# A change to a kernel

A Trainium2 kernel in raw Bass. Each change is traced through the code before it is run; then its result is given, and at the end why.

## The inputs

From the reference program:

~~~python
kernel_name = 'mk_dlrm_tower_d1_rec_r8_9862b5'
~~~

The reference program's inputs, by name, type and shape:

~~~text
dense_ctx: float32 [2048, 16]
ids: int32 [2048, 27]
tbl_0: float32 [125000, 128]
tbl_1: float32 [12500, 128]
tbl_2: float32 [12500, 128]
tbl_3: float32 [1250, 128]
tbl_4: float32 [1000, 128]
tbl_5: float32 [1000, 128]
tbl_6: float32 [12500, 128]
tbl_7: float32 [1000, 128]
tbl_8: float32 [12500, 128]
tbl_9: float32 [12500, 128]
tbl_10: float32 [1250, 128]
tbl_11: float32 [1000, 128]
tbl_12: float32 [1250, 128]
tbl_13: float32 [1000, 128]
tbl_14: float32 [1250, 128]
tbl_15: float32 [12500, 128]
tbl_16: float32 [1000, 128]
tbl_17: float32 [12500, 128]
tbl_18: float32 [1000, 128]
tbl_19: float32 [1250, 128]
tbl_20: float32 [1250, 128]
tbl_21: float32 [1000, 128]
tbl_22: float32 [1000, 128]
tbl_23: float32 [1000, 128]
tbl_24: float32 [1250, 128]
tbl_25: float32 [1000, 128]
tbl_26: float32 [1000, 128]
W_top1: float32 [367, 512]
b_top1: float32 [512]
W_top2: float32 [512, 256]
b_top2: float32 [256]
W_top3: float32 [256, 1]
~~~

## The kernel

This version passes the check below.

~~~python
import concourse.bass as bass
from concourse import mybir
from contextlib import ExitStack
BATCH = 2048
FEATURES = 27
TABLE_ROWS = [125000, 12500, 12500, 1250, 1000, 1000, 12500, 1000, 12500, 12500, 1250, 1000, 1250, 1000, 1250, 12500,
              1000, 12500, 1000, 1250, 1250, 1000, 1000, 1000, 1250, 1000, 1000]
DIM = 128
DENSE = 16
HIDDEN1 = 512
HIDDEN2 = 256
P = 128
N_LOOKUP = 8
LOOKUP_ROWS = min(TABLE_ROWS)
LOOKUP = [f for f in range(FEATURES) if TABLE_ROWS[f] == LOOKUP_ROWS][:N_LOOKUP]
GATHER = [f for f in range(FEATURES) if f not in LOOKUP]
PART_ROWS = 8
LOOKUP_PARTS = LOOKUP_ROWS // PART_ROWS
ORDER = GATHER + LOOKUP
CHUNK = 256
N_CHUNKS = BATCH // CHUNK
GROUP = 4
LANE = CHUNK // GROUP
HALVES = CHUNK // P
COLS = GROUP * FEATURES
PAIRS = 2
PAIR_USED = GROUP // PAIRS * FEATURES
PAIR_COLS = 64
USED_COLS = PAIR_COLS + PAIR_USED
DIST = (FEATURES - 1) // 2
N_TILE = FEATURES // 3
PAIR_ROWS = N_TILE * DIST
DENSE_ROWS = (P - PAIR_ROWS, DENSE - (P - PAIR_ROWS), 0)
K_ROWS = tuple(PAIR_ROWS + d for d in DENSE_ROWS)
F_PER_SLOT = 4
SLOTS = [list(range(f, min(f + F_PER_SLOT, len(GATHER)))) for f in range(0, len(GATHER), F_PER_SLOT)]
N_GATHERS = HALVES * len(SLOTS)
T_PER_BANK = 4
N_GRAMS = LANE // T_PER_BANK
X_ROWS = FEATURES + DIST
UNIT_ROWS = 4
UNITS_PER_TABLE = PART_ROWS // UNIT_ROWS
N_UNITS = N_LOOKUP * UNITS_PER_TABLE
UNIT_RING = 4
LOOKUP_BANKS = 2
GATHER_BANKS = 2
STAGES = 4
FIRST_RATIO = 1.4
TABLES_AHEAD = 2
def first_order():
    order, gathers = [], 0
    for k in range(2 * N_LOOKUP):
        order.append((("lookup0", "lookup1")[k // N_LOOKUP], k % N_LOOKUP))
        while gathers < N_GATHERS and (gathers + 2) * FIRST_RATIO <= k + 1:
            order.append(("gather", gathers))
            gathers += 1
    return order + [("gather", k) for k in range(gathers, N_GATHERS)]
def step_order(with_gather, with_lookup):
    order = []
    gathers = iter(range(N_GATHERS))
    def gather():
        k = next(gathers, None)
        if with_gather and k is not None:
            order.append(("gather", k))
    for b in range(N_GRAMS):
        order.append(("gram", b))
        if b % 5 == 4:
            gather()
    mlp = {N_LOOKUP - 3: "layer1", N_LOOKUP - 2: "layer2", N_LOOKUP - 1: "layer3"}
    for k in range(N_LOOKUP):
        if with_lookup:
            order.append(("lookup", k))
        if k in mlp:
            order.append((mlp[k], 0))
        gather()
    return order
def dlrm_tower(nc, dense_t, ids, lookup_ids, tables, w1, b1, w2, b2, w3, y_out):
    fp32, fp32r, i32 = mybir.dt.float32, mybir.dt.float32r, mybir.dt.int32
    ALU, ACT = mybir.AluOpType, mybir.ActivationFunctionType
    o1_tiles, o2_tiles = HIDDEN1 // P, HIDDEN2 // P
    with ExitStack() as ctx:
        def sbuf(name, shape, dt=fp32):
            return ctx.enter_context(nc.sbuf_tensor(name, shape, dt))
        def psum(name):
            return ctx.enter_context(nc.psum_tensor(name, [P, 512], fp32))
        def semaphore(name):
            return ctx.enter_context(nc.semaphore(name))
        x_dram = nc.dram_tensor("gram_dram", [X_ROWS, FEATURES, GROUP, LANE], fp32, kind="Internal").ap()
        identity = sbuf("identity", [P, P])
        index = [sbuf(f"index{p}", [P, HALVES, FEATURES], i32) for p in range(2)]
        rows = [sbuf(f"rows{g}", [P, len(SLOTS[g]) * DIM]) for g in range(len(SLOTS))]
        table_hi = sbuf("table_hi", [LOOKUP_PARTS, N_LOOKUP, PART_ROWS, DIM], fp32r)
        table_lo = sbuf("table_lo", [LOOKUP_PARTS, N_LOOKUP, PART_ROWS, DIM], fp32r)
        row_number_int = sbuf("row_number_int", [P, PART_ROWS], i32)
        row_number = sbuf("row_number", [P, PART_ROWS])
        ids_all = sbuf("ids_all", [P, N_LOOKUP, CHUNK], i32)
        one_hot = [sbuf(f"one_hot{i}", [LOOKUP_PARTS, UNIT_ROWS, CHUNK], fp32r) for i in range(UNIT_RING)]
        emb = [sbuf(f"emb{p}", [P, LANE, PAIRS, PAIR_COLS]) for p in range(2)]
        gram = sbuf("gram", [P, PAIR_USED, LANE])
        z = sbuf("z", [P, 3, CHUNK])
        w1_sb = sbuf("w1_sb", [P, 3, HIDDEN1])
        w2_sb = sbuf("w2_sb", [P, o1_tiles, HIDDEN2])
        w3_sb = sbuf("w3_sb", [P, o2_tiles])
        b1_sb = sbuf("b1_sb", [P, o1_tiles])
        b2_sb = sbuf("b2_sb", [P, o2_tiles])
        h1 = sbuf("h1", [P, o1_tiles, CHUNK])
        h2 = sbuf("h2", [P, o2_tiles, CHUNK])
        y_sb = sbuf("y_sb", [1, CHUNK])
        gather_ps = [psum(f"gather_ps{i}") for i in range(GATHER_BANKS)]
        lookup_ps = [psum(f"lookup_ps{i}")[:, 0:CHUNK] for i in range(LOOKUP_BANKS)]
        gram_ps = [psum(f"gram_ps{i}") for i in range(2)]
        h1_ps = [psum(f"h1_ps{i}") for i in range(2)]
        h2_ps = h1_ps[1]
        y_ps = h1_ps[0][0:1, 0:CHUNK]
        weights_in = semaphore("weights_in")
        ident_zero = semaphore("ident_zero")
        consts_ready = semaphore("consts_ready")
        row_number_ready = semaphore("row_number_ready")
        stage_in = [semaphore(f"stage_in{i}") for i in range(STAGES)]
        table_hi_ready = semaphore("table_hi_ready")
        table_lo_ready = semaphore("table_lo_ready")
        pad_ready = semaphore("pad_ready")
        index_ready = [semaphore(f"index_ready{p}") for p in range(2)]
        rows_in = [semaphore(f"rows_in{g}") for g in range(len(SLOTS))]
        transposed = semaphore("transposed")
        gather_out = semaphore("gather_out")
        ids_ready = semaphore("ids_ready")
        unit_ready = semaphore("unit_ready")
        unit_free = semaphore("unit_free")
        lookup_out = semaphore("lookup_out")
        gram_full = semaphore("gram_full")
        gram_out_act = semaphore("gram_out_act")
        gram_out_dve = semaphore("gram_out_dve")
        x_written = semaphore("x_written")
        z_ready = semaphore("z_ready")
        l1_full = semaphore("l1_full")
        h1_ready = semaphore("h1_ready")
        l2_full = semaphore("l2_full")
        h2_ready = semaphore("h2_ready")
        l3_full = semaphore("l3_full")
        y_ready = semaphore("y_ready")
        y_stored = semaphore("y_stored")
        sp_passed = semaphore("sp_passed")
        pool_passed = semaphore("pool_passed")
        ROWS_FREE = len(SLOTS)
        GATHER_FREE = GATHER_BANKS
        LOOKUP_FREE = LOOKUP_BANKS
        GRAM_FREE = 2
        DMA_FREE = 16
        N_WEIGHTS = 7
        X_WRITES = 16 * 2 * GROUP
        Z_READS = 16 * 5
        def settle(engine):
            engine.sem_inc(sp_passed if engine is nc.sync else pool_passed, 1)
        def gram_block(q, b):
            return gram[64 * q:64 * q + PAIR_USED, :, b * T_PER_BANK:(b + 1) * T_PER_BANK]
        def gram_block_ps(q, b):
            src = gram_ps[b % 2][64 * q:64 * q + PAIR_USED, 0:T_PER_BANK * COLS]
            return src.rearrange("m (t c) -> m c t", c=COLS)[:, q * PAIR_USED:(q + 1) * PAIR_USED, :]
        def stage(i):
            flat = emb[1][:, :, :, :].rearrange("p t q c -> p (t q c)")
            return flat[0:LOOKUP_PARTS, i * PART_ROWS * DIM:(i + 1) * PART_ROWS * DIM]
        block = ctx.enter_context(nc.Block())
        @block.sync
        def _(sp):
            sp.sem_inc(x_written, DMA_FREE)
            sp.sem_inc(z_ready, DMA_FREE)
            sp.sem_inc(y_stored, DMA_FREE)
            def load_index(c, p):
                src = ids[bass.ds(c * CHUNK, CHUNK), :].rearrange("(h p) f -> p h f", p=P)
                sp.dma_start(index[p][:, :, :], src).then_inc(index_ready[p], 16)
            def load_ids(c):
                src = lookup_ids[:, bass.ds(c * CHUNK, CHUNK)]
                sp.dma_start(ids_all[:, :, :], src.partition_broadcast(P)).then_inc(ids_ready, 16)
            def load_table(k):
                src = tables[LOOKUP[k]].rearrange("(p r) d -> p (r d)", r=PART_ROWS)
                sp.dma_start(stage(k % STAGES), src).then_inc(stage_in[k % STAGES], 16)
            load_index(0, 0)
            load_ids(0)
            for k in range(STAGES):
                load_table(k)
            load_index(1, 1)
            for k in range(STAGES, N_LOOKUP):
                sp.wait_ge(table_hi_ready, k - STAGES + 1)
                sp.wait_ge(table_lo_ready, k - STAGES + 1)
                load_table(k)
            k0 = 0
            for k in range(3):
                sp.dma_start(w1_sb[0:K_ROWS[k], k, :], w1[k0:k0 + K_ROWS[k], :]).then_inc(weights_in, 16)
                k0 += K_ROWS[k]
            sp.dma_start(w2_sb[:, :, :], w2.rearrange("(k p) o -> p k o", p=P)).then_inc(weights_in, 16)
            sp.dma_start(w3_sb[:, :], w3).then_inc(weights_in, 16)
            sp.dma_start(b1_sb[:, :], b1).then_inc(weights_in, 16)
            sp.dma_start(b2_sb[:, :], b2).then_inc(weights_in, 16)
            sp.wait_ge(unit_ready, N_UNITS)
            load_ids(1)
            def step(c, p, prefetch):
                if prefetch:
                    sp.wait_ge(unit_ready, (c + 2) * N_UNITS)
                    settle(sp)
                    load_ids(c + 2)
                    sp.wait_ge(transposed, (c + 1) * N_GATHERS + ROWS_FREE)
                    settle(sp)
                    load_index(c + 2, p)
                sp.wait_ge(gram_out_act, (c + 1) * N_GRAMS + GRAM_FREE)
                sp.wait_ge(gram_out_dve, (c + 1) * N_GRAMS + GRAM_FREE)
                settle(sp)
                sp.wait_ge(z_ready, c * Z_READS + DMA_FREE)
                settle(sp)
                for s in range(GROUP):
                    r = 64 * (s // 2) + FEATURES * (s % 2)
                    cols = slice(FEATURES * (s % 2), FEATURES * (s % 2 + 1))
                    sp.dma_start(x_dram[0:FEATURES, :, s, :], gram[r:r + FEATURES, cols, :]
                                 ).then_inc(x_written, 16)
                    sp.dma_start(x_dram[FEATURES:X_ROWS, :, s, :], gram[r:r + DIST, cols, :]
                                 ).then_inc(x_written, 16)
                sp.wait_ge(l1_full, c + 1)
                sp.wait_ge(x_written, (c + 1) * X_WRITES + DMA_FREE)
                settle(sp)
                row = FEATURES * CHUNK
                for k in range(3):
                    n0 = k * N_TILE
                    src = bass.AP(x_dram.tensor, (n0 + 1) * row + n0 * CHUNK,
                                  [[row + CHUNK, N_TILE], [row, DIST], [1, CHUNK]])
                    sp.dma_start(z[0:PAIR_ROWS, k, :], src).then_inc(z_ready, 16)
                sp.dma_start(z[PAIR_ROWS:K_ROWS[0], 0, :],
                             dense_t[0:DENSE_ROWS[0], bass.ds(c * CHUNK, CHUNK)]).then_inc(z_ready, 16)
                sp.dma_start(z[PAIR_ROWS:K_ROWS[1], 1, :],
                             dense_t[DENSE_ROWS[0]:DENSE, bass.ds(c * CHUNK, CHUNK)]).then_inc(z_ready, 16)
                sp.wait_ge(y_ready, c + 2)
                settle(sp)
                sp.dma_start(y_out[bass.ds(c * CHUNK, CHUNK), :].rearrange("b o -> o b"),
                             y_sb[:, :]).then_inc(y_stored, 16)
            with sp.Fori(0, N_CHUNKS // 2 - 1) as i:
                step(i * 2, 0, True)
                step(i * 2 + 1, 1, True)
            step(N_CHUNKS - 2, 0, False)
            step(N_CHUNKS - 1, 1, False)
            sp.wait_ge(y_stored, 16 * N_CHUNKS + DMA_FREE)
        @block.gpsimd
        def _(pool):
            def gathers(c, p, use):
                pool.wait_ge(index_ready[p], (use + 1) * 16)
                settle(pool)
                for k in range(N_GATHERS):
                    h, g = divmod(k, len(SLOTS))
                    pool.wait_ge(transposed, c * N_GATHERS + k + 1)
                    settle(pool)
                    for j, n in enumerate(SLOTS[g]):
                        f = ORDER[n]
                        pool.indirect_dma_start(
                            rows[g][:, j * DIM:(j + 1) * DIM], None, tables[f],
                            bass.IndirectOffsetOnAxis(index[p][:, h, f:f + 1], 0)).then_inc(rows_in[g], 16)
            nc.gpsimd.iota(row_number_int[:, :], [[1, PART_ROWS]], base=0, channel_multiplier=PART_ROWS
                           ).then_inc(consts_ready, 1)
            nc.gpsimd.memset(identity[:, :], 0.0).then_inc(ident_zero, 1)
            pool.wait_ge(ident_zero, 1)
            nc.gpsimd.affine_select(out=identity[:, :], in_=identity[:, :], compare_op=ALU.not_equal, fill=1.0,
                                    base=0, pattern=[[-1, P]], channel_multiplier=1).then_inc(consts_ready, 1)
            with pool.Fori(0, N_CHUNKS // 2) as i:
                gathers(i * 2, 0, i)
                gathers(i * 2 + 1, 1, i)
        @block.tensor
        def _(pe):
            pe.sem_inc(transposed, ROWS_FREE)
            pe.sem_inc(unit_free, UNIT_RING)
            pe.sem_inc(l1_full, 1)
            def gather(c, k):
                g = k % len(SLOTS)
                pe.wait_ge(rows_in[g], (c * HALVES + k // len(SLOTS) + 1) * 16 * len(SLOTS[g]))
                pe.wait_ge(gather_out, c * N_GATHERS + k + 1)
                for j in range(len(SLOTS[g])):
                    last = nc.tensor.transpose(gather_ps[k % GATHER_BANKS][:, j * P:(j + 1) * P],
                                               rows[g][:, j * DIM:(j + 1) * DIM], identity[:, :])
                last.then_inc(transposed, 1)
            def lookup(c, k):
                pe.wait_ge(lookup_out, c * N_LOOKUP + k + 1)
                for u in range(UNITS_PER_TABLE):
                    unit = k * UNITS_PER_TABLE + u
                    pe.wait_ge(unit_ready, c * N_UNITS + unit + 1)
                    for r in range(UNIT_ROWS):
                        row = u * UNIT_ROWS + r
                        for table in (table_hi, table_lo):
                            last = nc.tensor.matmul(lookup_ps[k % LOOKUP_BANKS], table[:, k, row, :],
                                                    one_hot[unit % UNIT_RING][:, r, :],
                                                    start=(row == 0 and table is table_hi),
                                                    stop=(row == PART_ROWS - 1 and table is table_lo))
                    last.then_inc(unit_free, 1)
            def gram_bank(c, p, b):
                pe.wait_ge(gram_out_act, c * N_GRAMS + b + 1)
                pe.wait_ge(gram_out_dve, c * N_GRAMS + b + 1)
                for t in range(T_PER_BANK):
                    group = emb[p][:, b * T_PER_BANK + t, :, :]
                    last = nc.tensor.matmul(gram_ps[b % 2][0:USED_COLS, t * COLS:(t + 1) * COLS],
                                            group.rearrange("d q c -> d (q c)")[:, 0:USED_COLS],
                                            group[:, :, 0:PAIR_USED],
                                            start=True, stop=True)
                last.then_inc(gram_full, 1)
            def layer1(c):
                pe.wait_ge(z_ready, (c + 1) * Z_READS + DMA_FREE)
                pe.wait_ge(y_ready, c + 1)
                for o in range(o1_tiles):
                    for k in range(3):
                        last = nc.tensor.matmul(h1_ps[o // 2][:, (o % 2) * CHUNK:(o % 2 + 1) * CHUNK],
                                                w1_sb[0:K_ROWS[k], k, o * P:(o + 1) * P], z[0:K_ROWS[k], k, :],
                                                start=(k == 0), stop=(k == 2))
                last.then_inc(l1_full, 1)
            def layer2(c):
                pe.wait_ge(h1_ready, c + 1)
                for o in range(o2_tiles):
                    for k in range(o1_tiles):
                        last = nc.tensor.matmul(h2_ps[:, o * CHUNK:(o + 1) * CHUNK],
                                                w2_sb[:, k, o * P:(o + 1) * P], h1[:, k, :],
                                                start=(k == 0), stop=(k == o1_tiles - 1))
                last.then_inc(l2_full, 1)
            def layer3(c):
                pe.wait_ge(h2_ready, c + 1)
                for k in range(o2_tiles):
                    last = nc.tensor.matmul(y_ps, w3_sb[:, k:k + 1], h2[:, k, :],
                                            start=(k == 0), stop=(k == o2_tiles - 1))
                last.then_inc(l3_full, 1)
            def step(c, p, with_gather, with_lookup):
                pe.wait_ge(gather_out, (c + 1) * N_GATHERS + GATHER_FREE)
                pe.wait_ge(lookup_out, (c + 1) * N_LOOKUP + LOOKUP_FREE)
                for what, k in step_order(with_gather, with_lookup):
                    if what == "gram":
                        gram_bank(c, p, k)
                    elif what == "gather":
                        gather(c + 1, k)
                    elif what == "lookup":
                        lookup(c + 2, k)
                    elif what == "layer1":
                        layer1(c)
                    elif what == "layer2":
                        layer2(c)
                    else:
                        layer3(c)
            pe.wait_ge(consts_ready, 2)
            for what, k in first_order():
                if what == "gather":
                    gather(0, k)
                elif what == "lookup0":
                    pe.wait_ge(table_hi_ready, k + 1)
                    pe.wait_ge(table_lo_ready, k + 1)
                    lookup(0, k)
                else:
                    lookup(1, k)
            pe.wait_ge(pad_ready, 2)
            pe.wait_ge(weights_in, 16 * N_WEIGHTS)
            with pe.Fori(0, N_CHUNKS // 2 - 1) as i:
                step(i * 2, 0, True, True)
                step(i * 2 + 1, 1, True, True)
            step(N_CHUNKS - 2, 0, True, False)
            step(N_CHUNKS - 1, 1, False, False)
        @block.scalar
        def _(act):
            act.sem_inc(gather_out, GATHER_FREE)
            act.sem_inc(lookup_out, LOOKUP_FREE)
            act.sem_inc(gram_out_act, GRAM_FREE)
            act.sem_inc(y_ready, 1)
            def copy_gather(c, p, k):
                h, g = divmod(k, len(SLOTS))
                n0, n = SLOTS[g][0], len(SLOTS[g])
                act.wait_ge(transposed, c * N_GATHERS + k + 1 + ROWS_FREE)
                dst = emb[p][:, :, h, 0:PAIR_USED].rearrange("d t (s f) -> d f s t", f=FEATURES)
                nc.scalar.activation(dst[:, n0:n0 + n, :, :],
                                     gather_ps[k % GATHER_BANKS][:, 0:n * P].rearrange("d (f s t) -> d f s t", f=n, s=2),
                                     ACT.Copy).then_inc(gather_out, 1)
            def copy_lookup(c, p, k):
                act.wait_ge(unit_free, c * N_UNITS + (k + 1) * UNITS_PER_TABLE + UNIT_RING)
                dst = emb[p][:, :, :, 0:PAIR_USED].rearrange("d t q (s f) -> d f q s t", f=FEATURES)
                nc.scalar.activation(dst[:, len(GATHER) + k, :, :, :],
                                     lookup_ps[k % LOOKUP_BANKS].rearrange("d (q s t) -> d q s t", q=PAIRS, t=LANE),
                                     ACT.Copy).then_inc(lookup_out, 1)
            def relu1(c):
                act.wait_ge(l1_full, c + 2)
                for o in range(o1_tiles):
                    last = nc.scalar.activation(h1[:, o, :], h1_ps[o // 2][:, (o % 2) * CHUNK:(o % 2 + 1) * CHUNK],
                                                ACT.Relu, bias=b1_sb[:, o:o + 1])
                last.then_inc(h1_ready, 1)
            def relu2(c):
                act.wait_ge(l2_full, c + 1)
                for o in range(o2_tiles):
                    last = nc.scalar.activation(h2[:, o, :], h2_ps[:, o * CHUNK:(o + 1) * CHUNK],
                                                ACT.Relu, bias=b2_sb[:, o:o + 1])
                last.then_inc(h2_ready, 1)
            def copy_y(c):
                act.wait_ge(l3_full, c + 1)
                act.wait_ge(y_stored, c * 16 + DMA_FREE)
                nc.scalar.activation(y_sb[:, :], y_ps, ACT.Copy).then_inc(y_ready, 1)
            def step(c, p, with_gather, with_lookup):
                act.wait_ge(x_written, c * X_WRITES + DMA_FREE)
                for what, k in step_order(with_gather, with_lookup):
                    if what == "gram":
                        act.wait_ge(gram_full, c * N_GRAMS + k + 1)
                        nc.scalar.activation(gram_block(0, k), gram_block_ps(0, k), ACT.Copy
                                             ).then_inc(gram_out_act, 1)
                    elif what == "gather":
                        copy_gather(c + 1, 1 - p, k)
                    elif what == "lookup":
                        copy_lookup(c + 2, p, k)
                    elif what == "layer1":
                        relu1(c)
                    elif what == "layer2":
                        relu2(c)
                    else:
                        copy_y(c)
            def table_high(k):
                act.wait_ge(stage_in[k % STAGES], (k // STAGES + 1) * 16)
                nc.scalar.activation(table_hi[:, k, :, :].rearrange("p r d -> p (r d)"), stage(k % STAGES), ACT.Copy
                                     ).then_inc(table_hi_ready, 1)
            for what, k in first_order():
                if what == "gather":
                    copy_gather(0, 0, k)
                elif what == "lookup0":
                    for n in range(k + TABLES_AHEAD if k else 0, min(k + 1 + TABLES_AHEAD, N_LOOKUP)):
                        table_high(n)
                    copy_lookup(0, 0, k)
                else:
                    act.wait_ge(table_lo_ready, N_LOOKUP)
                    copy_lookup(1, 1, k)
            act.wait_ge(weights_in, 16 * N_WEIGHTS)
            with act.Fori(0, N_CHUNKS // 2 - 1) as i:
                step(i * 2, 0, True, True)
                step(i * 2 + 1, 1, True, True)
            step(N_CHUNKS - 2, 0, True, False)
            step(N_CHUNKS - 1, 1, False, False)
        @block.vector
        def _(dve):
            dve.sem_inc(gram_out_dve, GRAM_FREE)
            def unit(c, u):
                k, u0 = divmod(u, UNITS_PER_TABLE)
                dve.wait_ge(unit_free, c * N_UNITS + u + 1)
                for r in range(UNIT_ROWS):
                    row = u0 * UNIT_ROWS + r
                    last = nc.vector.tensor_scalar(one_hot[u % UNIT_RING][:, r, :], ids_all[0:LOOKUP_PARTS, k, :],
                                                   row_number[0:LOOKUP_PARTS, row:row + 1], None, ALU.is_equal)
                last.then_inc(unit_ready, 1)
            nc.vector.memset(emb[0][:, :, :, PAIR_USED:], 0.0).then_inc(pad_ready, 1)
            dve.wait_ge(consts_ready, 1)
            nc.vector.tensor_copy(row_number[:, :], row_number_int[:, :]).then_inc(row_number_ready, 1)
            dve.wait_ge(row_number_ready, 1)
            dve.wait_ge(ids_ready, 16)
            for k in range(N_LOOKUP):
                dve.wait_ge(table_hi_ready, k + 1)
                nc.vector.tensor_tensor(table_lo[:, k, :, :].rearrange("p r d -> p (r d)"), stage(k % STAGES),
                                        table_hi[:, k, :, :].rearrange("p r d -> p (r d)").bitcast(fp32),
                                        ALU.subtract).then_inc(table_lo_ready, 1)
                for u in range(UNITS_PER_TABLE):
                    unit(0, k * UNITS_PER_TABLE + u)
            dve.wait_ge(table_lo_ready, N_LOOKUP)
            nc.vector.memset(emb[1][:, :, :, PAIR_USED:], 0.0).then_inc(pad_ready, 1)
            dve.wait_ge(ids_ready, 2 * 16)
            for u in range(N_UNITS):
                unit(1, u)
            def step(c, with_lookup):
                dve.wait_ge(x_written, c * X_WRITES + DMA_FREE)
                for b in range(N_GRAMS):
                    dve.wait_ge(gram_full, c * N_GRAMS + b + 1)
                    nc.vector.tensor_copy(gram_block(1, b), gram_block_ps(1, b)).then_inc(gram_out_dve, 1)
                    if with_lookup and b >= N_GRAMS - UNIT_RING:
                        if b == N_GRAMS - UNIT_RING:
                            dve.wait_ge(ids_ready, (c + 3) * 16)
                        unit(c + 2, b - (N_GRAMS - UNIT_RING))
                if with_lookup:
                    for u in range(UNIT_RING, N_UNITS):
                        unit(c + 2, u)
            with dve.Fori(0, N_CHUNKS // 2 - 1) as i:
                step(i * 2, True)
                step(i * 2 + 1, True)
            step(N_CHUNKS - 2, False)
            step(N_CHUNKS - 1, False)
def layer1_row_order():
    order, dense = [], FEATURES * (FEATURES - 1) // 2
    for k in range(3):
        for n in range(k * N_TILE, (k + 1) * N_TILE):
            for distance in range(1, DIST + 1):
                m = (n + distance) % FEATURES
                hi, lo = max(ORDER[n], ORDER[m]), min(ORDER[n], ORDER[m])
                order.append(hi * (hi - 1) // 2 + lo)
        order += list(range(dense, dense + DENSE_ROWS[k]))
        dense += DENSE_ROWS[k]
    return order
def kernel(**inputs):
    import numpy as np
    import concourse.bacc as bacc
    from concourse.bass_utils import run_bass_kernel_spmd
    def columns(v):
        return np.ascontiguousarray(np.asarray(v).reshape(-1, P).T)
    nc = bacc.Bacc("TRN2", target_bir_lowering=False, num_devices=1)
    arrays = {
        "dense_t": np.ascontiguousarray(np.asarray(inputs["dense_ctx"]).T),
        "ids": np.asarray(inputs["ids"]),
        "lookup_ids": np.ascontiguousarray(np.asarray(inputs["ids"]).T[LOOKUP]),
        "w1": np.ascontiguousarray(np.asarray(inputs["W_top1"])[layer1_row_order()]),
        "b1": columns(inputs["b_top1"]),
        "w2": np.asarray(inputs["W_top2"]),
        "b2": columns(inputs["b_top2"]),
        "w3": columns(inputs["W_top3"]),
    }
    for f in range(FEATURES):
        arrays[f"tbl_{f}"] = np.asarray(inputs[f"tbl_{f}"])
    aps = {k: nc.dram_tensor(k, v.shape, mybir.dt.from_np(v.dtype), kind="ExternalInput").ap()
           for k, v in arrays.items()}
    y = nc.dram_tensor("y", (BATCH, 1), mybir.dt.float32, kind="ExternalOutput").ap()
    dlrm_tower(nc, aps["dense_t"], aps["ids"], aps["lookup_ids"], [aps[f"tbl_{f}"] for f in range(FEATURES)],
               aps["w1"], aps["b1"], aps["w2"], aps["b2"], aps["w3"], y)
    result = run_bass_kernel_spmd(nc, [arrays], core_ids=[0])
    return result.results[0]["y"]
~~~

## The check

Each version is built for the chip and then run in the instruction-level simulator with its race detector on. The run must end, and the outputs must be finite and agree with the reference within bounds. A version can fail by a data race, a semaphore race, a deadlock, NaN or inf, wrong values, a read of memory that it has not written, or a refusal by the build. The simulator fills memory that was never written with NaN and refuses most reads of bytes that still belong to an earlier tile. The race detector takes semaphore waits and drains, with what follows from them, as order. Queue order serves between TensorE's matmuls and transposes, except in the row-tile case below; on another engine it does not order a compute instruction's write after an earlier compute instruction's read, whatever the distance. It also counts as data races, when nothing orders them, two engines on one PSUM bank and 32-partition quadrant, reads included; two matmuls from different row tiles of one tiling mode into one bank and quadrant; and two Pool instructions in which different Q7 cores both read or both write the same 16 partitions, the cores being counted from each operand's start partition. A wait on an engine's compute instruction covers its earlier compute instructions. Most reads of SBUF or PSUM bytes last written under another tensor's name are refused, padding included.

## Change 1, to the kernel above

~~~diff
--- before.py
+++ after.py
@@ -23,13 +23,11 @@
 LANE = CHUNK // GROUP
 HALVES = CHUNK // P
 COLS = GROUP * FEATURES
-PAIRS = 2
-PAIR_USED = GROUP // PAIRS * FEATURES
-PAIR_COLS = 64
-USED_COLS = PAIR_COLS + PAIR_USED
+QUAD = 32
+USED_COLS = (GROUP - 1) * QUAD + FEATURES
 DIST = (FEATURES - 1) // 2
-N_TILE = FEATURES // 3
-PAIR_ROWS = N_TILE * DIST
+N_TILES = (9, 9, 8)
+PAIR_ROWS = 9 * DIST
 DENSE_ROWS = (P - PAIR_ROWS, DENSE - (P - PAIR_ROWS), 0)
 K_ROWS = tuple(PAIR_ROWS + d for d in DENSE_ROWS)
 F_PER_SLOT = 4
@@ -37,7 +35,6 @@
 N_GATHERS = HALVES * len(SLOTS)
 T_PER_BANK = 4
 N_GRAMS = LANE // T_PER_BANK
-X_ROWS = FEATURES + DIST
 UNIT_ROWS = 4
 UNITS_PER_TABLE = PART_ROWS // UNIT_ROWS
 N_UNITS = N_LOOKUP * UNITS_PER_TABLE
@@ -85,7 +82,7 @@
             return ctx.enter_context(nc.psum_tensor(name, [P, 512], fp32))
         def semaphore(name):
             return ctx.enter_context(nc.semaphore(name))
-        x_dram = nc.dram_tensor("gram_dram", [X_ROWS, FEATURES, GROUP, LANE], fp32, kind="Internal").ap()
+        x_dram = nc.dram_tensor("gram_dram", [FEATURES, FEATURES, GROUP, LANE], fp32, kind="Internal").ap()
         identity = sbuf("identity", [P, P])
         index = [sbuf(f"index{p}", [P, HALVES, FEATURES], i32) for p in range(2)]
         rows = [sbuf(f"rows{g}", [P, len(SLOTS[g]) * DIM]) for g in range(len(SLOTS))]
@@ -95,8 +92,8 @@
         row_number = sbuf("row_number", [P, PART_ROWS])
         ids_all = sbuf("ids_all", [P, N_LOOKUP, CHUNK], i32)
         one_hot = [sbuf(f"one_hot{i}", [LOOKUP_PARTS, UNIT_ROWS, CHUNK], fp32r) for i in range(UNIT_RING)]
-        emb = [sbuf(f"emb{p}", [P, LANE, PAIRS, PAIR_COLS]) for p in range(2)]
-        gram = sbuf("gram", [P, PAIR_USED, LANE])
+        emb = [sbuf(f"emb{p}", [P, LANE, GROUP, QUAD]) for p in range(2)]
+        gram = sbuf("gram", [GROUP * QUAD, FEATURES, LANE])
         z = sbuf("z", [P, 3, CHUNK])
         w1_sb = sbuf("w1_sb", [P, 3, HIDDEN1])
         w2_sb = sbuf("w2_sb", [P, o1_tiles, HIDDEN2])
@@ -148,17 +145,18 @@
         GRAM_FREE = 2
         DMA_FREE = 16
         N_WEIGHTS = 7
-        X_WRITES = 16 * 2 * GROUP
-        Z_READS = 16 * 5
+        X_WRITES = 16 * GROUP
+        Z_READS = 16 * 6
         def settle(engine):
             engine.sem_inc(sp_passed if engine is nc.sync else pool_passed, 1)
-        def gram_block(q, b):
-            return gram[64 * q:64 * q + PAIR_USED, :, b * T_PER_BANK:(b + 1) * T_PER_BANK]
-        def gram_block_ps(q, b):
-            src = gram_ps[b % 2][64 * q:64 * q + PAIR_USED, 0:T_PER_BANK * COLS]
-            return src.rearrange("m (t c) -> m c t", c=COLS)[:, q * PAIR_USED:(q + 1) * PAIR_USED, :]
+        def copy_grams(copy, b, samples, done):
+            for sample in samples:
+                r = slice(QUAD * sample, QUAD * sample + FEATURES)
+                src = gram_ps[b % 2][r, 0:T_PER_BANK * COLS].rearrange("m (t s n) -> m s n t", s=GROUP, n=FEATURES)
+                last = copy(gram[r, :, b * T_PER_BANK:(b + 1) * T_PER_BANK], src[:, sample, :, :])
+            last.then_inc(done, 1)
         def stage(i):
-            flat = emb[1][:, :, :, :].rearrange("p t q c -> p (t q c)")
+            flat = emb[1][:, :, :, :].rearrange("p t s f -> p (t s f)")
             return flat[0:LOOKUP_PARTS, i * PART_ROWS * DIM:(i + 1) * PART_ROWS * DIM]
         block = ctx.enter_context(nc.Block())
         @block.sync
@@ -202,31 +200,28 @@
                     sp.wait_ge(transposed, (c + 1) * N_GATHERS + ROWS_FREE)
                     settle(sp)
                     load_index(c + 2, p)
-                sp.wait_ge(gram_out_act, (c + 1) * N_GRAMS + GRAM_FREE)
-                sp.wait_ge(gram_out_dve, (c + 1) * N_GRAMS + GRAM_FREE)
+                sp.wait_ge(z_ready, c * Z_READS + DMA_FREE)
+                sp.wait_ge(l1_full, c + 1)
                 settle(sp)
-                sp.wait_ge(z_ready, c * Z_READS + DMA_FREE)
-                settle(sp)
-                for s in range(GROUP):
-                    r = 64 * (s // 2) + FEATURES * (s % 2)
-                    cols = slice(FEATURES * (s % 2), FEATURES * (s % 2 + 1))
-                    sp.dma_start(x_dram[0:FEATURES, :, s, :], gram[r:r + FEATURES, cols, :]
-                                 ).then_inc(x_written, 16)
-                    sp.dma_start(x_dram[FEATURES:X_ROWS, :, s, :], gram[r:r + DIST, cols, :]
-                                 ).then_inc(x_written, 16)
-                sp.wait_ge(l1_full, c + 1)
-                sp.wait_ge(x_written, (c + 1) * X_WRITES + DMA_FREE)
-                settle(sp)
-                row = FEATURES * CHUNK
-                for k in range(3):
-                    n0 = k * N_TILE
-                    src = bass.AP(x_dram.tensor, (n0 + 1) * row + n0 * CHUNK,
-                                  [[row + CHUNK, N_TILE], [row, DIST], [1, CHUNK]])
-                    sp.dma_start(z[0:PAIR_ROWS, k, :], src).then_inc(z_ready, 16)
                 sp.dma_start(z[PAIR_ROWS:K_ROWS[0], 0, :],
                              dense_t[0:DENSE_ROWS[0], bass.ds(c * CHUNK, CHUNK)]).then_inc(z_ready, 16)
                 sp.dma_start(z[PAIR_ROWS:K_ROWS[1], 1, :],
                              dense_t[DENSE_ROWS[0]:DENSE, bass.ds(c * CHUNK, CHUNK)]).then_inc(z_ready, 16)
+                sp.wait_ge(gram_out_act, (c + 1) * N_GRAMS + GRAM_FREE)
+                sp.wait_ge(gram_out_dve, (c + 1) * N_GRAMS + GRAM_FREE)
+                settle(sp)
+                for s in range(GROUP):
+                    sp.dma_start(x_dram[:, :, s, :], gram[QUAD * s:QUAD * s + FEATURES, :, :]
+                                 ).then_inc(x_written, 16)
+                sp.wait_ge(x_written, (c + 1) * X_WRITES + DMA_FREE)
+                settle(sp)
+                diagonal = (FEATURES + 1) * CHUNK
+                for k in range(3):
+                    src = bass.AP(x_dram.tensor, sum(N_TILES[:k]) * diagonal + CHUNK,
+                                  [[diagonal, N_TILES[k]], [CHUNK, DIST], [1, CHUNK]])
+                    sp.dma_start(z[0:N_TILES[k] * DIST, k, :], src).then_inc(z_ready, 16)
+                src = bass.AP(x_dram.tensor, (DIST + 1) * CHUNK, [[diagonal, DIST], [1, CHUNK]])
+                sp.dma_start(z[N_TILES[2] * DIST:PAIR_ROWS, 2, :], src).then_inc(z_ready, 16)
                 sp.wait_ge(y_ready, c + 2)
                 settle(sp)
                 sp.dma_start(y_out[bass.ds(c * CHUNK, CHUNK), :].rearrange("b o -> o b"),
@@ -292,8 +287,8 @@
                 for t in range(T_PER_BANK):
                     group = emb[p][:, b * T_PER_BANK + t, :, :]
                     last = nc.tensor.matmul(gram_ps[b % 2][0:USED_COLS, t * COLS:(t + 1) * COLS],
-                                            group.rearrange("d q c -> d (q c)")[:, 0:USED_COLS],
-                                            group[:, :, 0:PAIR_USED],
+                                            group.rearrange("d s f -> d (s f)")[:, 0:USED_COLS],
+                                            group[:, :, 0:FEATURES],
                                             start=True, stop=True)
                 last.then_inc(gram_full, 1)
             def layer1(c):
@@ -362,15 +357,14 @@
                 h, g = divmod(k, len(SLOTS))
                 n0, n = SLOTS[g][0], len(SLOTS[g])
                 act.wait_ge(transposed, c * N_GATHERS + k + 1 + ROWS_FREE)
-                dst = emb[p][:, :, h, 0:PAIR_USED].rearrange("d t (s f) -> d f s t", f=FEATURES)
-                nc.scalar.activation(dst[:, n0:n0 + n, :, :],
+                dst = emb[p][:, :, 2 * h:2 * h + 2, n0:n0 + n].rearrange("d t s f -> d f s t")
+                nc.scalar.activation(dst,
                                      gather_ps[k % GATHER_BANKS][:, 0:n * P].rearrange("d (f s t) -> d f s t", f=n, s=2),
                                      ACT.Copy).then_inc(gather_out, 1)
             def copy_lookup(c, p, k):
                 act.wait_ge(unit_free, c * N_UNITS + (k + 1) * UNITS_PER_TABLE + UNIT_RING)
-                dst = emb[p][:, :, :, 0:PAIR_USED].rearrange("d t q (s f) -> d f q s t", f=FEATURES)
-                nc.scalar.activation(dst[:, len(GATHER) + k, :, :, :],
-                                     lookup_ps[k % LOOKUP_BANKS].rearrange("d (q s t) -> d q s t", q=PAIRS, t=LANE),
+                dst = emb[p][:, :, :, len(GATHER) + k].rearrange("d t s -> d s t")
+                nc.scalar.activation(dst, lookup_ps[k % LOOKUP_BANKS].rearrange("d (s t) -> d s t", s=GROUP),
                                      ACT.Copy).then_inc(lookup_out, 1)
             def relu1(c):
                 act.wait_ge(l1_full, c + 2)
@@ -393,8 +387,7 @@
                 for what, k in step_order(with_gather, with_lookup):
                     if what == "gram":
                         act.wait_ge(gram_full, c * N_GRAMS + k + 1)
-                        nc.scalar.activation(gram_block(0, k), gram_block_ps(0, k), ACT.Copy
-                                             ).then_inc(gram_out_act, 1)
+                        copy_grams(nc.scalar.copy, k, (0, 1), gram_out_act)
                     elif what == "gather":
                         copy_gather(c + 1, 1 - p, k)
                     elif what == "lookup":
@@ -436,7 +429,7 @@
                     last = nc.vector.tensor_scalar(one_hot[u % UNIT_RING][:, r, :], ids_all[0:LOOKUP_PARTS, k, :],
                                                    row_number[0:LOOKUP_PARTS, row:row + 1], None, ALU.is_equal)
                 last.then_inc(unit_ready, 1)
-            nc.vector.memset(emb[0][:, :, :, PAIR_USED:], 0.0).then_inc(pad_ready, 1)
+            nc.vector.memset(emb[0][:, :, :, FEATURES:], 0.0).then_inc(pad_ready, 1)
             dve.wait_ge(consts_ready, 1)
             nc.vector.tensor_copy(row_number[:, :], row_number_int[:, :]).then_inc(row_number_ready, 1)
             dve.wait_ge(row_number_ready, 1)
@@ -449,7 +442,7 @@
                 for u in range(UNITS_PER_TABLE):
                     unit(0, k * UNITS_PER_TABLE + u)
             dve.wait_ge(table_lo_ready, N_LOOKUP)
-            nc.vector.memset(emb[1][:, :, :, PAIR_USED:], 0.0).then_inc(pad_ready, 1)
+            nc.vector.memset(emb[1][:, :, :, FEATURES:], 0.0).then_inc(pad_ready, 1)
             dve.wait_ge(ids_ready, 2 * 16)
             for u in range(N_UNITS):
                 unit(1, u)
@@ -457,7 +450,7 @@
                 dve.wait_ge(x_written, c * X_WRITES + DMA_FREE)
                 for b in range(N_GRAMS):
                     dve.wait_ge(gram_full, c * N_GRAMS + b + 1)
-                    nc.vector.tensor_copy(gram_block(1, b), gram_block_ps(1, b)).then_inc(gram_out_dve, 1)
+                    copy_grams(nc.vector.tensor_copy, b, (2, 3), gram_out_dve)
                     if with_lookup and b >= N_GRAMS - UNIT_RING:
                         if b == N_GRAMS - UNIT_RING:
                             dve.wait_ge(ids_ready, (c + 3) * 16)
@@ -473,11 +466,13 @@
 def layer1_row_order():
     order, dense = [], FEATURES * (FEATURES - 1) // 2
     for k in range(3):
-        for n in range(k * N_TILE, (k + 1) * N_TILE):
-            for distance in range(1, DIST + 1):
-                m = (n + distance) % FEATURES
-                hi, lo = max(ORDER[n], ORDER[m]), min(ORDER[n], ORDER[m])
-                order.append(hi * (hi - 1) // 2 + lo)
+        n0 = sum(N_TILES[:k])
+        elements = [n * (FEATURES + 1) + d for n in range(n0, n0 + N_TILES[k]) for d in range(1, DIST + 1)]
+        if k == 2:
+            elements += [n * (FEATURES + 1) + DIST + 1 for n in range(DIST)]
+        for m, n in (divmod(e, FEATURES) for e in elements):
+            hi, lo = max(ORDER[n], ORDER[m]), min(ORDER[n], ORDER[m])
+            order.append(hi * (hi - 1) // 2 + lo)
         order += list(range(dense, dense + DENSE_ROWS[k]))
         dense += DENSE_ROWS[k]
     return order
~~~

### Trace

1. The hunks in order.
   - Constants: `PAIRS`, `PAIR_USED`, `PAIR_COLS`, `N_TILE` and `X_ROWS` go. `QUAD = 32`, `USED_COLS = 123` and `N_TILES = (9, 9, 8)` arrive. `PAIR_ROWS` is still 117.
   - Buffers: `x_dram` becomes [27, 27, 4, 64], `emb` [128, 64, 4, 32], `gram` [128, 27, 64].
   - Counts and helpers: `X_WRITES` is 64, `Z_READS` is 96, `copy_grams` replaces `gram_block`/`gram_block_ps`, and `stage` is renamed inside.
   - SP step: `z_ready` and `l1_full` waits first, then the dense loads, gram waits, four x writes, four z reads from x.
   - PE: `gram_bank` operands.
   - ACT: destinations of `copy_gather` and `copy_lookup`, and two gram copies per bank.
   - DVE: pad memsets from column 27, two gram copies per bank.
   - Host: `layer1_row_order`.

2. Names and space. Do removed names survive? `N_TILE` was used in the SP step, in `PAIR_ROWS` and in the row order, all rewritten. `PAIR_USED` was in `USED_COLS`, the `gram` shape, the helpers, memsets, matmul and copies, all rewritten. `X_ROWS` was only in `x_dram` and its writes. None is left. `emb` holds 64*4*32 = 8192 floats per partition, the same as 64*2*64, and `gram` falls from 13824 to 6912 bytes. `stage(3)` ends at float 4096 of 8192, inside `emb[1]`.

3. Gather copy. The bank holds column f*128 + s*64 + t for half h. The destination `emb[p][:, :, 2 * h:2 * h + 2, n0:n0 + n].rearrange("d t s f -> d f s t")` is [128, n, 2, 64], and the source is [128, n, 2, 64]. For k=0: h=0, n0=0, samples 0 and 1, features 0..3. For k=9: h=1, g=4, n0=16, n=3, samples 2 and 3, features 16..18. Batch position s*64+t holds for both halves.

4. Lookup copy. The integer index at column 19+k drops a dimension, leaving [128, 64, 4], then [128, 4, 64]. The source `"d (s t) -> d s t", s=GROUP` is [128, 4, 64]. k=0 writes column 19, k=7 column 26. With gathers 0..18, columns 0..26 are all covered. Both copies are fp32 with at most three free dimensions.

5. Are the stationary pad columns written before the matmul reads them? The stationary operand is flat columns 0..122, which takes in pads 27..31, 59..63 and 91..95. `memset(emb[0][:, :, :, FEATURES:], 0.0)` and its twin for `emb[1]` write 27..31 of every group, and PE holds `pe.wait_ge(pad_ready, 2)`. The `emb[1]` memset follows `dve.wait_ge(table_lo_ready, N_LOOKUP)`, and DVE has also waited on every `table_hi_ready`, so no staging read is pending. `copy_lookup(1, 1, k)` on ACT waits for `table_lo_ready` and touches columns 19..26, disjoint from the pads. No NaN enters here.

6. Gram matmul. The moving operand `group[:, :, 0:FEATURES]` is 4*27 = 108 columns, and the output is [0:123, t*108:(t+1)*108]. t=3 ends at column 432, below 512, so one bank holds it. Every t uses `start=True, stop=True` with disjoint columns and accumulates nothing, so clearing the bank's written bits costs nothing. Row 32s+m, column t*108+s*27+n is sample s's product (m, n).

7. `copy_grams`. The source view "m (t s n) -> m s n t" with the sample selected is [27, 27, 4], and the destination `gram[r, :, 4b:4b+4]` is [27, 27, 4]. ACT takes partitions 0..26 and 32..58, DVE 64..90 and 96..122. Could the two engines collide in one bank? The Trainium skill's page "PSUM — Partial Sum Buffer" states that different quadrants of one bank may be accessed together. ACT stays in quadrants 0 and 1, DVE in 2 and 3, so they cannot.

8. PE reuse of the bank. With `GRAM_FREE` = 2, the wait for `c * 16 + b + 1` is met once the copies of bank b-2 are done. b=0, c=0 needs 1 and has 2. b=2 needs 3, one completed block from each engine. The increment now rides on the second of two copies, and a wait on an engine's compute instruction covers its earlier compute instructions. Exactly one increment per block remains, so `N_GRAMS` counts are unchanged and both copies are finished.

9. `gram` reuse. ACT and DVE wait `x_written` >= c*64+16 before a chunk's copies. SP issues four x writes of 16 each: c=0 ends at 80, which is what c=1 waits for; c=7 waits for 464 and ends at 528. SP issues chunk c's writes only after both gram counts reach (c+1)*16+2, which lies after both engines' `x_written` waits. No increment of chunk c can meet the earlier wait. Rows 27..31 of each gram quadrant are never read.

10. `z_ready` and z reuse. Per chunk there are two dense loads, three diagonal reads and the extra one: 6*16 = 96. The start wait is c*96+16: c=0 is met by the initial 16, and c=1 needs 112, all of chunk 0's. PE waits for (c+1)*96+16, the full sum. The dense loads now run before gram is ready. May PE still be reading z? `sp.wait_ge(l1_full, c + 1)` comes first: the seed is 1, so it means c layer-1 groups are complete. The next chunk's increments need `l1_full` = c+2, which follows PE's `z_ready` wait, so that threshold cannot be met by a later chunk's increments.

11. Does moving `l1_full` forward close a cycle? At step c, SP has already passed `y_ready` >= c+1 in step c-1, which needs layer 3 of c-1 and hence its layer 1. At c=0 the seed meets it. Nothing new is waited for.

12. `x_dram` ordering. Chunk c writes it after `z_ready` >= c*96+16, which covers all earlier reads. Chunk c's reads follow `x_written` >= (c+1)*64+16, so every write has landed. The Trainium skill's page "DMA: Bandwidth & Descriptors" requires precisely this completion wait rather than queue order. The four writes differ in s and the z writes differ in rows or k.

13. The diagonal walk. Element e = m*27+n lies at e*256. Tile k starts at n0 = 0, 9, 18 and reads n*28+d for d=1..13. n=0 gives (0,1)..(0,13). n=14, d=13 gives 405 = (15,0). n=25, d=13 gives 713 = (26,11), below 729. Do wraps repeat or miss pairs? A wrapped element is (n+1, n+d-27), cyclic distance d-1 from row n+1, exactly that row's wrapping distances up to 12. Left over is distance 13 for rows 14..26, the pairs (0,14)..(12,26). The extra read starts at 14*256 with step 28*256, 13 times: (0,14), (1,15), ..., (12,26). The total is 26*13+13 = 351 = 27*26/2, with no diagonal element, since d=1 wraps only at n=26.

14. Destinations and host order. Tiles 0 and 1 fill rows 0..116. Tile 2 fills 8*13 = 104 rows, and the extra read fills 104..116. The source [8,13,256] against [104,256] has equal counts, with dim 0 alone naming the partitions. Dense rows 117..127 and 117..121 follow. `layer1_row_order` lists n, then d, then `n*28+14` for k==2, and then dense, the same order as z. `divmod(e, FEATURES)` and hi/lo suit the symmetric gram.

15. Operand legality. The starting partitions 32, 64 and 96 with 27 rows stay inside a quadrant. `nc.scalar.copy` takes output and input; PSUM reads by ACT and DVE are legal. The source AP's inner two dims are contiguous (13*256), yet its count still matches [117, 256].

16. Weighing. The riskiest new access is the early dense write into z, closed by `sp.wait_ge(l1_full, c + 1)`. The next is the wrapped diagonal read, closed by the 351-pair count and the matching host order. What remains is only how the builder splits the contiguous source run. The forecast is a pass.

Verdict before the run: it passes the check (chance of passing: 93 in 100).

### Result

The version passed the check.

## Why change 1 passed

A near version read memory that it had not written, or went out of bounds:

~~~text
RuntimeError: Attempt to read data for psum tensor gram_ps0 (id: 5) accessed memory that's partially uninitialized
~~~

From that version to this one:

~~~diff
--- before.py
+++ after.py
@@ -152,5 +152,5 @@
         def copy_grams(copy, b, samples, done):
             for sample in samples:
-                r = slice(QUAD * sample, QUAD * (sample + 1))
+                r = slice(QUAD * sample, QUAD * sample + FEATURES)
                 src = gram_ps[b % 2][r, 0:T_PER_BANK * COLS].rearrange("m (t s n) -> m s n t", s=GROUP, n=FEATURES)
                 last = copy(gram[r, :, b * T_PER_BANK:(b + 1) * T_PER_BANK], src[:, sample, :, :])
~~~

The place most easily broken is the height of each PSUM read in `copy_grams`. The matmul writes `gram_ps[b % 2][0:USED_COLS, ...]`, with `USED_COLS` = 3*32 + 27 = 123, so partitions 0..122 are written and 123..127 never are. `r = slice(QUAD * sample, QUAD * sample + FEATURES)` makes sample 3 read 96..122, which ends exactly at the last written row.

The near version read `QUAD * (sample + 1)`, so sample 3 read 96..127 and took in the five unwritten rows. That fits the message "partially uninitialized" on `gram_ps0`, the bank of every even b, b = 0 first. The message does not name the instruction, but only the DVE copy of samples (2, 3) reads that bank past partition 122. Samples 0 to 2 would also have read rows 27..31, 59..63 and 91..95, but those were written: the stationary operand covers those pad columns, which the memsets from `FEATURES:` had zeroed.

The deciding rule, that every byte a PSUM copy reads must have been written, comes from the stated check and the message; the row counts come from the code. In the near version the extra rows would land in `gram` rows that no x write reads, so harm to the output on a chip is unlikely; not run.

The trace in hindsight. The forecast was right. No single step posed the question the near version answers. Step 6 gives the output as [0:123, ...], and step 7 gives the reads as "DVE 64..90 and 96..122"; together they show the read inside the written rows, but the trace used step 7 only for bank collisions. Step 5 closed the other unwritten-memory risk, the SBUF pads.

The recount of 432 columns, 64 and 96 increments per chunk, 80, 112, 464, 528, elements 405 and 713, and 351 pairs agrees with the code. The doubt left in step 16, how the builder splits the contiguous source run, is settled by the result: the build accepted the access and the simulated outputs agreed with the reference.

To carry over. When a matmul's output is packed by quadrant and its last group is not padded to 32 rows, compare the last partition each PSUM copy reads with the last partition the matmul writes.
